# Phase 4 vector stream: regrouping of the second activation quantisation's scale arithmetic between the `largest` and `requant` stages

A Trainium2 kernel in raw Bass, reviewed for correctness before it was run.

## The reference

~~~python
import numpy as np
import jax
import jax.numpy as jnp
def _softmax(x, axis=-1):
    return jax.nn.softmax(x, axis=axis)
def _gelu(x):
    return jax.nn.gelu(x, approximate=True)
def _silu(x):
    return jax.nn.silu(x)
def _sigmoid(x):
    return jax.nn.sigmoid(x)
def _layernorm(x, axis=-1, eps=1e-05):
    m = jnp.mean(x, axis=axis, keepdims=True)
    v = jnp.var(x, axis=axis, keepdims=True)
    return (x - m) / jnp.sqrt(v + eps)
def _scatter_add(tgt, idx, src, axis=0):
    return tgt.at[idx].add(src)
def _segment_sum(src, seg, n):
    return jax.ops.segment_sum(src, seg, n)
kernel_name = 'mk_xattn_ffn_d2_seqx_r8_40024c'
def setup_inputs(seed: int=0):
    np.random.seed(seed)
    _w = jnp.asarray
    def _rec_inputs():
        import jax
        import jax.numpy as jnp
        _rk = jax.random.key(seed)
        x = -0.0002928 + 1 * jax.random.normal(jax.random.fold_in(_rk, 1), (64, 64, 128), jnp.float32)
        _lenS = 64 - jax.random.randint(jax.random.fold_in(_rk, 7), (64,), 0, max(1, 64 // 4) + 1, jnp.int32)
        _lenS2 = 64 - jax.random.randint(jax.random.fold_in(_rk, 8), (64,), 0, max(1, 64 // 4) + 1, jnp.int32)
        _ctx_512P = jax.random.normal(jax.random.fold_in(_rk, 11), (64, 16, 64), jnp.float32)
        _ctx_512c = jax.random.dirichlet(jax.random.fold_in(_rk, 511), 0.3 * jnp.ones((16,), jnp.float32), (64, 64))
        _ctx_512t = jnp.einsum('bsk,bkd->bsd', _ctx_512c, _ctx_512P)
        _ctx_512t = _ctx_512t * jax.lax.rsqrt(jnp.mean(jnp.square(_ctx_512t)) + 1e-12) * 0.953939
        ctx_512 = -1.52775e-05 + 0.999936 * (_ctx_512t + 0.3 * jax.random.normal(jax.random.fold_in(_rk, 611), (64, 64, 64), jnp.float32))
        itok_BxS2xS_0_7 = jax.random.randint(jax.random.fold_in(_rk, 12), (64, 64, 64), 0, 8, jnp.int32)
        return (x, ctx_512, itok_BxS2xS_0_7)
    x, ctx_512, itok_BxS2xS_0_7 = _rec_inputs()
    def _L0_xattn_setup():
        import jax, jax.numpy as jnp
        import numpy as np
        NUM_HEADS = 16
        HEAD_DIM = 64
        Q_DIM = 128
        KV_DIM = 64
        INNER = NUM_HEADS * HEAD_DIM
        key = jax.random.key(seed)
        ks = jax.random.split(key, 7)
        B, N, M = (32, 128, 256)
        q = jax.random.normal(ks[0], (B, N, Q_DIM), dtype=jnp.float32)
        kv = jax.random.normal(ks[1], (B, M, KV_DIM), dtype=jnp.float32)
        Wq = jax.random.normal(ks[2], (Q_DIM, INNER), dtype=jnp.float32) / np.sqrt(Q_DIM)
        Wk = jax.random.normal(ks[3], (KV_DIM, INNER), dtype=jnp.float32) / np.sqrt(KV_DIM)
        Wv = jax.random.normal(ks[4], (KV_DIM, INNER), dtype=jnp.float32) / np.sqrt(KV_DIM)
        Wo = jax.random.normal(ks[5], (INNER, Q_DIM), dtype=jnp.float32) / np.sqrt(INNER)
        bo = jax.random.normal(ks[6], (Q_DIM,), dtype=jnp.float32) * 0.01
        return {'q': q, 'kv': kv, 'Wq': Wq, 'Wk': Wk, 'Wv': Wv, 'Wo': Wo, 'bo': bo}
    _L0_xattn_all = _L0_xattn_setup()
    _L0_xattn_in = {k: v for k, v in _L0_xattn_all.items() if k in ('Wq', 'Wk', 'Wv', 'Wo', 'bo')}
    del _L0_xattn_all
    def _L0_ffn_setup():
        import jax, jax.numpy as jnp
        import numpy as np
        E, K = (8, 4)
        B, S, D = (4, 128, 128)
        H = D * 2 * 4 // 3
        def _swiglu(u, w1, w2, w3):
            h = jnp.einsum('...d,hd->...h', u, w1)
            v = jnp.einsum('...d,hd->...h', u, w2)
            return jnp.einsum('...h,dh->...d', jax.nn.sigmoid(h) * h * v, w3)
        key = jax.random.key(seed)
        ks = jax.random.split(key, 9)
        std = 0.02
        return {'x': jax.random.normal(ks[0], (B, S, D), jnp.float32), 'Wg': jax.random.normal(ks[1], (E, D), jnp.float32) * std, 'routing_bias': jnp.zeros((E,), jnp.float32), 'W1': jax.random.normal(ks[2], (E, H, D), jnp.float32) * std, 'W2': jax.random.normal(ks[3], (E, H, D), jnp.float32) * std, 'W3': jax.random.normal(ks[4], (E, D, H), jnp.float32) * std, 'Ws1': jax.random.normal(ks[5], (H, D), jnp.float32) * std, 'Ws2': jax.random.normal(ks[6], (H, D), jnp.float32) * std, 'Ws3': jax.random.normal(ks[7], (D, H), jnp.float32) * std}
    _L0_ffn_all = _L0_ffn_setup()
    _L0_ffn_in = {k: v for k, v in _L0_ffn_all.items() if k in ('Wg', 'routing_bias', 'W1', 'W2', 'W3', 'Ws1', 'Ws2', 'Ws3')}
    del _L0_ffn_all
    def _L1_xattn_setup():
        import jax, jax.numpy as jnp
        import numpy as np
        key = jax.random.key(seed)
        k1, k2, k3, k4, k5 = jax.random.split(key, 5)
        B, K, S, E, I, D = (4, 2, 64, 8, 128, 256)
        x = jax.random.normal(k1, (B, S, I), dtype=jnp.float32)
        weights = jax.random.uniform(k2, (B, K, S), dtype=jnp.float32)
        ensembles = jax.random.randint(k3, (B, K, S), 0, E, dtype=jnp.int64)
        lim1 = float(np.sqrt(6.0 / (D + I)))
        proj_in = jax.random.uniform(k4, (E, D, I), dtype=jnp.float32, minval=-lim1, maxval=lim1)
        proj_out = jax.random.uniform(k5, (E, I, D), dtype=jnp.float32, minval=-lim1, maxval=lim1)
        return {'x': x, 'weights': weights, 'ensembles': ensembles, 'proj_in': proj_in, 'proj_out': proj_out}
    _L1_xattn_all = _L1_xattn_setup()
    _L1_xattn_in = {k: v for k, v in _L1_xattn_all.items() if k in ('proj_in', 'proj_out')}
    del _L1_xattn_all
    def _L1_ffn_setup():
        import jax, jax.numpy as jnp
        import numpy as np
        HIDDEN = 128
        INNER = 512
        def _weight_quant(w):
            scale = 1.0 / jnp.clip(jnp.mean(jnp.abs(w)), 1e-05)
            wq = jnp.clip(jnp.round(w * scale), -1.0, 1.0) / scale
            return w + jax.lax.stop_gradient(wq - w)
        def _act_quant(x):
            scale = 127.0 / jnp.clip(jnp.max(jnp.abs(x), axis=-1, keepdims=True), 1e-05)
            xq = jnp.clip(jnp.round(x * scale), -128.0, 127.0) / scale
            return x + jax.lax.stop_gradient(xq - x)
        def _bitlinear(x, w):
            return jnp.einsum('bsi,oi->bso', _act_quant(x), _weight_quant(w))
        key = jax.random.key(seed)
        k0, k1, k2, k3 = jax.random.split(key, 4)
        x = jax.random.normal(k0, (4, 256, HIDDEN), dtype=jnp.float32)
        w_gate = jax.random.normal(k1, (INNER, HIDDEN), dtype=jnp.float32) / np.sqrt(HIDDEN)
        w_up = jax.random.normal(k2, (INNER, HIDDEN), dtype=jnp.float32) / np.sqrt(HIDDEN)
        w_down = jax.random.normal(k3, (HIDDEN, INNER), dtype=jnp.float32) / np.sqrt(INNER)
        return {'x': x, 'w_gate': w_gate, 'w_up': w_up, 'w_down': w_down}
    _L1_ffn_all = _L1_ffn_setup()
    _L1_ffn_in = {k: v for k, v in _L1_ffn_all.items() if k in ('w_gate', 'w_up', 'w_down')}
    del _L1_ffn_all
    return {'x': x, 'ctx_512': ctx_512, 'itok_BxS2xS_0_7': itok_BxS2xS_0_7, 'L0_xattn_Wq': _L0_xattn_in['Wq'], 'L0_xattn_Wk': _L0_xattn_in['Wk'], 'L0_xattn_Wv': _L0_xattn_in['Wv'], 'L0_xattn_Wo': _L0_xattn_in['Wo'], 'L0_xattn_bo': _L0_xattn_in['bo'], 'L0_ffn_Wg': _L0_ffn_in['Wg'], 'L0_ffn_routing_bias': _L0_ffn_in['routing_bias'], 'L0_ffn_W1': _L0_ffn_in['W1'], 'L0_ffn_W2': _L0_ffn_in['W2'], 'L0_ffn_W3': _L0_ffn_in['W3'], 'L0_ffn_Ws1': _L0_ffn_in['Ws1'], 'L0_ffn_Ws2': _L0_ffn_in['Ws2'], 'L0_ffn_Ws3': _L0_ffn_in['Ws3'], 'L1_xattn_proj_in': _L1_xattn_in['proj_in'], 'L1_xattn_proj_out': _L1_xattn_in['proj_out'], 'L1_ffn_w_gate': _L1_ffn_in['w_gate'], 'L1_ffn_w_up': _L1_ffn_in['w_up'], 'L1_ffn_w_down': _L1_ffn_in['w_down']}
def reference(x, ctx_512, itok_BxS2xS_0_7, L0_xattn_Wq, L0_xattn_Wk, L0_xattn_Wv, L0_xattn_Wo, L0_xattn_bo, L0_ffn_Wg, L0_ffn_routing_bias, L0_ffn_W1, L0_ffn_W2, L0_ffn_W3, L0_ffn_Ws1, L0_ffn_Ws2, L0_ffn_Ws3, L1_xattn_proj_in, L1_xattn_proj_out, L1_ffn_w_gate, L1_ffn_w_up, L1_ffn_w_down):
    import jax
    import jax.numpy as jnp
    def _L0_xattn_ref(q, kv, Wq, Wk, Wv, Wo, bo):
        import jax, jax.numpy as jnp
        import numpy as np
        NUM_HEADS = 16
        HEAD_DIM = 64
        Q_DIM = 128
        KV_DIM = 64
        INNER = NUM_HEADS * HEAD_DIM
        B, N, _ = q.shape
        M = kv.shape[1]
        scale = HEAD_DIM ** (-0.5)
        qh = (q @ Wq).reshape(B, N, NUM_HEADS, HEAD_DIM).transpose(0, 2, 1, 3)
        kh = (kv @ Wk).reshape(B, M, NUM_HEADS, HEAD_DIM).transpose(0, 2, 1, 3)
        vh = (kv @ Wv).reshape(B, M, NUM_HEADS, HEAD_DIM).transpose(0, 2, 1, 3)
        scores = jnp.einsum('bhnd,bhmd->bhnm', qh, kh) * scale
        attn = jax.nn.softmax(scores, axis=-1)
        out = jnp.einsum('bhnm,bhmd->bhnd', attn, vh)
        out = out.transpose(0, 2, 1, 3).reshape(B, N, INNER)
        return out @ Wo + bo
    def _L0_ffn_ref(x, Wg, routing_bias, W1, W2, W3, Ws1, Ws2, Ws3):
        import jax, jax.numpy as jnp
        import numpy as np
        E, K = (8, 4)
        B, S, D = (4, 128, 128)
        H = D * 2 * 4 // 3
        def _swiglu(u, w1, w2, w3):
            h = jnp.einsum('...d,hd->...h', u, w1)
            v = jnp.einsum('...d,hd->...h', u, w2)
            return jnp.einsum('...h,dh->...d', jax.nn.sigmoid(h) * h * v, w3)
        gate = jnp.einsum('bsd,ed->bse', x, Wg) + routing_bias
        _, top_idx = jax.lax.top_k(gate, K)
        mask = jax.nn.one_hot(top_idx, E, dtype=gate.dtype).sum(-2)
        masked_gate = jnp.where(mask > 0, gate, -jnp.inf)
        probs = jax.nn.softmax(masked_gate, axis=-1)
        weights = probs * mask
        out = _swiglu(x, Ws1, Ws2, Ws3)
        h1 = jnp.einsum('bsd,ehd->ebsh', x, W1)
        h2 = jnp.einsum('bsd,ehd->ebsh', x, W2)
        eo = jnp.einsum('ebsh,edh->ebsd', jax.nn.sigmoid(h1) * h1 * h2, W3)
        out = out + jnp.einsum('ebsd,bse->bsd', eo, weights)
        return out
    def _L1_xattn_ref(x, weights, ensembles, proj_in, proj_out):
        import jax, jax.numpy as jnp
        import numpy as np
        E = proj_in.shape[0]
        h = jax.nn.relu(jnp.einsum('edi,bsi->bsed', proj_in, x))
        o = jnp.einsum('eid,bsed->bsei', proj_out, h)
        onehot = jax.nn.one_hot(ensembles, E, dtype=x.dtype)
        gate = jnp.einsum('bks,bkse->bse', weights, onehot)
        return jnp.einsum('bsei,bse->bsi', o, gate)
    def _L1_ffn_ref(x, w_gate, w_up, w_down):
        import jax, jax.numpy as jnp
        import numpy as np
        HIDDEN = 128
        INNER = 512
        def _weight_quant(w):
            scale = 1.0 / jnp.clip(jnp.mean(jnp.abs(w)), 1e-05)
            wq = jnp.clip(jnp.round(w * scale), -1.0, 1.0) / scale
            return w + jax.lax.stop_gradient(wq - w)
        def _act_quant(x):
            scale = 127.0 / jnp.clip(jnp.max(jnp.abs(x), axis=-1, keepdims=True), 1e-05)
            xq = jnp.clip(jnp.round(x * scale), -128.0, 127.0) / scale
            return x + jax.lax.stop_gradient(xq - x)
        def _bitlinear(x, w):
            return jnp.einsum('bsi,oi->bso', _act_quant(x), _weight_quant(w))
        gate = jax.nn.silu(_bitlinear(x, w_gate))
        up = _bitlinear(x, w_up)
        return _bitlinear(gate * up, w_down)
    x = x + _L0_xattn_ref(_layernorm(x, axis=-1), ctx_512, L0_xattn_Wq, L0_xattn_Wk, L0_xattn_Wv, L0_xattn_Wo, L0_xattn_bo)
    x = x + _L0_ffn_ref(_layernorm(x, axis=-1), L0_ffn_Wg, L0_ffn_routing_bias, L0_ffn_W1, L0_ffn_W2, L0_ffn_W3, L0_ffn_Ws1, L0_ffn_Ws2, L0_ffn_Ws3)
    x = x + _L1_xattn_ref(_layernorm(x, axis=-1), ctx_512, itok_BxS2xS_0_7, L1_xattn_proj_in, L1_xattn_proj_out)
    x = x + _L1_ffn_ref(_layernorm(x, axis=-1), L1_ffn_w_gate, L1_ffn_w_up, L1_ffn_w_down)
    return x
_drawn_inputs = setup_inputs
def setup_inputs(seed=0):
    import zlib
    import numpy as np
    out = dict(_drawn_inputs(seed))
    spreads = {'L0_ffn_routing_bias': (0.0, 0.8)}
    factors = {'L0_xattn_bo': 6.28,
     'L0_ffn_Wg': 8.0,
     'L0_ffn_W1': 8.0,
     'L0_ffn_W2': 8.0,
     'L0_ffn_W3': 8.0,
     'L0_ffn_Ws1': 6.921,
     'L0_ffn_Ws2': 6.826,
     'L0_ffn_Ws3': 6.819,
     'L1_ffn_w_gate': 3.4,
     'L1_ffn_w_up': 3.291,
     'L1_ffn_w_down': 3.286}
    for name, (base, spread) in spreads.items():
        noise = np.random.default_rng([zlib.crc32(name.encode()), seed]).standard_normal(out[name].shape)
        drawn = base * np.exp(spread * noise) if base else spread * noise
        out[name] = jnp.asarray(drawn.astype(out[name].dtype))
    for name, factor in factors.items():
        out[name] = (out[name] * factor).astype(out[name].dtype)
    return out
~~~

## The kernel before

This version passed the check below.

Parts that the change does not touch are left out, as marked.

~~~python
import concourse.bass as bass
from concourse import mybir
from contextlib import ExitStack
fp32 = mybir.dt.float32
f32r = mybir.dt.float32r
bf16 = mybir.dt.bfloat16
int32 = mybir.dt.int32
ALU = mybir.AluOpType
ACT = mybir.ActivationFunctionType
AX = mybir.AxisListType
B, S, D = 64, 64, 128
DC = 64
TOK = B * S
P = 128
TILES = TOK // P
CT = 4
CHUNKS = TILES // CT
CW = CT * P
BPT = P // S
HEADS, HD = 16, 64
HP = HEADS // 2
E0, H0 = 9, D * 2 * 4 // 3
ER = E0 - 1
TOPK = 4
MAIN = H0 // P
REST = H0 - MAIN * P
RU = -(-E0 * REST // P)
NU0 = E0 * MAIN + RU
REST_LAST = E0 * REST - (RU - 1) * P
REST_PIECES = [[(e, max(0, m * P - e * REST), min(REST, (m + 1) * P - e * REST) - max(0, m * P - e * REST),
# ... lines 31 to 34 left out
EPS = 1e-5
ROUND = 1.5 * 2.0 ** 23
# ... lines 37 to 48 left out
class Ring:
    def __init__(self, banks, full, free, mid=None):
        self.banks, self.full, self.free, self.mid = banks, full, free, mid
    def bank(self, k):
# ... lines 53 to 63 left out
def kernel_program(nc, x, ctx_in, itok, Wq, Wk, Wv, Wo, bo, Wg, rbias, W1, W2, W3, Ws1, Ws2, Ws3,
                   p_in, p_out, w_gate, w_up, w_down, out, phases=4):
    top = ExitStack()
    with top:
        def sb(stack, name, shape, dt=fp32):
            return stack.enter_context(nc.sbuf_tensor(name, shape, dt))
        def sem(stack, name):
            return stack.enter_context(nc.semaphore(name))
        X = sb(top, "X", [P, TILES, D])
        MV = sb(top, "MV", [P, TILES, 2])
# ... lines 74 to 80 left out
        bank = [top.enter_context(nc.psum_tensor(f"bank{i}", [P, 512], fp32)) for i in range(8)]
        x_t = x.rearrange("b s d -> (b s) d").rearrange("(t p) d -> p t d", p=P)
        out_t = out.rearrange("b s d -> (b s) d").rearrange("(t p) d -> p t d", p=P)
        def residual(dve, me, got, c):
            part = X[:, bass.ds(c * CT, CT), :]
            me.done(dve.tensor_tensor(part, got[:, :].rearrange("p (t d) -> p t d", t=CT), part, ALU.add))
        def statistics(dve, me, bs, ag, c, free=None):
            me.wait()
            for j in range(CT):
                ins = dve.bn_stats(bs[:, j, :], X[:, c * CT + j, :])
                if j == 0 and free is not None:
                    ins.then_inc(free, 1)
                else:
# ... lines 94 to 99 left out
        def finish_deviation(stack, tag):
            dev = sb(stack, f"dev{tag}", [P, TILES])
            s_var, s_dev = sem(stack, f"s_var{tag}"), sem(stack, f"s_dev{tag}")
            def variance(dve):
                dve.tensor_scalar(dev[:, :], MV[:, :, 1], EPS, None, ALU.add).then_inc(s_var, 1)
            def on_vector(dve, me):
                dve.wait_ge(s_dev, 1)
# ... lines 107 to 112 left out
        def normalise(dve, me, st, xn, c, signal):
            me.done(dve.tensor_copy(st[:, :, :], MV[:, bass.ds(c * CT, CT), :]))
            me.wait()
            for j in range(CT):
                ins = dve.tensor_scalar(xn[:, j, :], X[:, c * CT + j, :], st[:, j, 0:1], st[:, j, 1:2],
                                        ALU.subtract, ALU.mult)
            ins.then_inc(signal, 1)
        p1 = ExitStack()
        with p1:
            GH, GL = (sb(p1, n, [P, HP, P], f32r) for n in ("GH", "GL"))
            VH, VL = (sb(p1, n, [P, HP, P], f32r) for n in ("VH", "VL"))
# ... lines 124 to 244 left out
            with ExitStack() as st1:
                XH, XL = (sb(st1, n, [P, CW], f32r) for n in ("XH", "XL"))
                QH, QL = (sb(st1, n, [P, HP, CW], f32r) for n in ("QH", "QL"))
                QB = sb(st1, "QB", [P, HP, CW], bf16)
                CH, CL = (sb(st1, n, [P, CT * BPT, P], f32r) for n in ("CH", "CL"))
                CB = sb(st1, "CB", [P, CT * BPT, P], bf16)
                PT = sb(st1, "PT", [P, HP, P])
                On = sb(st1, "On", [P, HEADS, HD])
                OH, OL = (sb(st1, n, [P, HP, CW], f32r) for n in ("OH", "OL"))
# ... lines 254 to 260 left out
                R = Ring(bank[0:2], sem(st1, "r_full"), sem(st1, "r_free"), sem(st1, "r_high"))
                A = Ring(bank[2:4], sem(st1, "scores_full"), sem(st1, "scores_free"))
                T = Ring(bank[4:6], sem(st1, "scoresT_full"), sem(st1, "scoresT_free"), sem(st1, "query_high"))
                O = Ring(bank[6:8], sem(st1, "o_full"), sem(st1, "o_free"))
# ... lines 265 to 269 left out
                Q_ORDER = (1, 3, 0, 5, 2, 7, 4, 6)
                TQ, RQ = (1, 3, 5, 7, 4, 6), (0, 2)
                GRP = [(0, 3), (3, 6), (6, HP)]
# ... lines 273 to 329 left out
                def start_order(do):
# ... lines 331 to 337 left out
                    do("max", 1, 0, 3, 0)
                def run(eng, do, clear=lambda: None):
                    start_order(do)
                    chunk_order(0, True, True, do)
# ... lines 342 to 346 left out
                with nc.Block() as block:
# ... lines 348 to 393 left out
                    def _(pe):
                        def do(stage, j, base, k, c, needs=None):
# ... lines 396 to 410 left out
                            elif stage == "query":
                                if j == Q_ORDER[0]:
                                    R.wait_read(pe, needs)
                                K = T if j in TQ else R
# ... lines 415 to 498 left out
                    def _(act):
# ... lines 500 to 506 left out
                        def do(stage, j, base, k, c, needs=None):
# ... lines 508 to 514 left out
                            elif stage == "query":
                                K = T if j in TQ else R
# ... lines 517 to 534 left out
                    def _(pool):
                        pool.memset(one[:, :, :], 1.0).then_inc(s_one, 1)
                        pool.wait_ge(s_one, 1)
                        def do(stage, j, base, k, c, needs=None):
                            n = base + k
                            if stage == "norm":
# ... lines 541 to 544 left out
                            elif stage == "ctxT":
                                R.wait_mid(pool, n + 1)
                                pool.tensor_tensor(CB[:, :, :], raw(CH[:, :, :]), one[:, :, :].to_broadcast([P, CT * BPT, P]), ALU.mult).then_inc(s_cb, 1)
                            elif stage == "query":
                                if j in TQ:
                                    pool.wait_ge(T.mid, len(TQ) * c + TQ.index(j) + 1)
                                else:
                                    R.wait_mid(pool, n)
                                pool.tensor_tensor(QB[:, j, :], raw(QH[:, j, :]), one[:, 0, :].to_broadcast([P, CW]), ALU.mult).then_inc(s_qb, 1)
                        run(pool, do)
                    @block.vector
                    def _(dve):
# ... lines 557 to 560 left out
                        def low(hi, lo, k, n, width=512, heads=1):
# ... lines 562 to 565 left out
                            dve.tensor_tensor(lo, got, raw(hi), ALU.subtract).then_inc(R.free, 1)
                        def do(stage, j, base, k, c, needs=None):
                            n = base + k
                            if stage == "norm":
# ... lines 570 to 599 left out
                            elif stage == "pv":
# ... lines 601 to 606 left out
                                dve.tensor_tensor(On[:, 2 * h0:2 * h1, :], got[:, :, 0:HD],
                                                  rd[:, 2 * h0:2 * h1].rearrange("p (h a) -> p h a", a=1).to_broadcast([P, w, HD]),
                                                  ALU.mult).then_inc(O.free, 1)
                            elif stage == "back":
                                O.wait_full(dve, n)
# ... lines 612 to 619 left out
        def turn_weights(name, st, s_in, loads, items, dev, gates, load, ternary=None):
# ... lines 621 to 623 left out
            K = Ring(bank[0:6], sem(st, name + "_full"), sem(st, name + "_free"), sem(st, name + "_high"))
# ... lines 625 to 667 left out
        HALF = 64
        def experts_phase(tag, st, NU, up, down, rows, weighted, gates):
            glu = len(up(0)) == 2
            NS = max(w for w in weighted if w is not None) + 1
            NG = sum(w is not None for w in weighted)
            user = [[u for u in range(NU) if weighted[u] == s] for s in range(NS)]
            HD = 3 if glu else 4
            LAG, TURN = (3, 1) if glu else (4, 2)
            AHEAD = 5
            NORM, NORMT = (9, 12) if glu else (10, 13)
            assert NU % HD == 0 and NU % 4 == 0 and NS % 2 == 0 and CHUNKS % 2 == 0
            XH, XL = ([sb(st, f"{n}{tag}{q}", [P, CW], f32r) for q in range(2)] for n in ("XH", "XL"))
            xn, stt = sb(st, "xn" + tag, [P, CT, D]), sb(st, "stt" + tag, [P, CT, 2])
            bs, ag = sb(st, "bs" + tag, [P, CT, 6]), sb(st, "ag" + tag, [P, CT, 2])
            act1 = sb(st, "act1" + tag, [P, 2, CW]) if glu else None
            hid = sb(st, "hid" + tag, [P, HD, CW])
            HH, HL = (sb(st, n + tag, [P, HD, CW], f32r) for n in ("HH", "HL"))
            WB = sb(st, "WB" + tag, [P, 2, CW])
# ... lines 686 to 688 left out
            EO = Ring(bank[4:6], None, sem(st, "eo_free" + tag))
            R = Ring(bank[6:7], sem(st, "r_full" + tag), sem(st, "r_free" + tag), sem(st, "r_high" + tag))
            WBK = Ring(bank[7:8], sem(st, "wb_full" + tag), sem(st, "wb_free" + tag))
            s_me, s_xn, s_gated, s_hi, s_lo, s_down = (
                sem(st, n + tag) for n in ("me", "x_normal", "hidden_weighted", "h_high", "h_low", "down_done"))
            RI = gates.items
# ... lines 695 to 701 left out
            def gated(c, u):
                return c * NG + sum(w is not None for w in weighted[:u + 1])
            def order(c, q, first, last, do):
                def past(stage, u):
# ... lines 706 to 709 left out
                for v in range(NU):
# ... lines 711 to 733 left out
                    if not last:
# ... lines 735 to 738 left out
                        for stage, step, i in gates.stages:
                            if v == step:
                                do(stage, r_item(c, i), c + 1, 1 - q)
            def run(eng, do, clear=lambda: None):
                do("norm", 0, 0, 0)
                do("normT", 0, 0, 0)
# ... lines 745 to 763 left out
            with nc.Block() as block:
                @block.tensor
                def _(pe):
                    def do(stage, v, c, q):
                        n = c * NU + v
                        if stage == "up":
                            if v == 0:
                                R.wait_read(pe, x_item(c))
                            for i, (hi, lo) in enumerate(up(v)):
                                U = (U1, U2)[i]
# ... lines 774 to 807 left out
                def _(act):
# ... lines 809 to 812 left out
                    def do(stage, v, c, q):
# ... lines 814 to 824 left out
                        elif stage == "hidden":
                            m = rows(v)
                            wait_count(act, s_down, n + 1 - HD)
                            if weighted[v] is None:
                                U2.wait_read(act, n)
                            else:
# ... lines 831 to 851 left out
                def _(pool):
                    def do(stage, v, c, q):
                        if stage == "up" and weighted[v] is not None:
                            m, s = rows(v), weighted[v]
                            (U2 if glu else U1).wait_read(pool, c * NU + v)
                            WBK.wait_read(pool, c * NS + s)
                            pool.tensor_tensor(hid[0:m, v % HD, :], hid[0:m, v % HD, :], WB[0:m, s % 2, :],
                                               ALU.mult).then_inc(s_gated, 1)
                    run(pool, do)
                @block.vector
                def _(dve):
# ... lines 863 to 865 left out
                    def do(stage, v, c, q):
                        n = c * NU + v
                        if stage == "up" and glu:
# ... lines 869 to 872 left out
                            dve.tensor_tensor(hid[0:m, v % HD, :], U2.bank(v)[0:m, :], act1[0:m, v % 2, :],
                                              ALU.mult).then_inc(U2.free, 1)
                        elif stage == "hidden":
                            m = rows(v)
# ... lines 877 to 898 left out
        class Router:
# ... lines 900 to 983 left out
            def rank(self, dve, me, R, n):
# ... lines 985 to 1003 left out
                me.done(dve.tensor_tensor(self.eq[:, :, :, :], self.eq[:, :, :, :],
                                          self.lower[:, :, :].rearrange("p (a e) f -> p a e f", a=1).to_broadcast(wide), ALU.mult))
                me.wait()
                me.done(dve.tensor_tensor(self.gt[:, :, :, :], self.gt[:, :, :, :], self.eq[:, :, :, :], ALU.add))
# ... lines 1008 to 1010 left out
            def weigh(self, dve, me, c):
                ex = self.ex
                dve.wait_ge(self.s_exp, c + 1)
                me.done(dve.scalar_tensor_tensor(self.w0[:, :, :], self.w0[:, :, :], float(TOPK), ex[:, :, :], ALU.is_lt, ALU.mult))
                me.wait()
                me.done(dve.tensor_reduce(self.total[:, :], self.w0[:, :, :], AX.X, ALU.add))
# ... lines 1017 to 1019 left out
                for a in range(2):
                    ins = dve.tensor_tensor(self.wtok[:, :, a, 1:1 + ER], self.w0[:, :, :],
                                            self.total[:, :].rearrange("p (t a) -> p t a", a=1).to_broadcast([P, CT, ER]),
                                            ALU.mult)
                    if a:
                        ins.then_inc(self.s_wtok, 1)
        class Gates:
# ... lines 1027 to 1072 left out
            def mask(self, dve, e, c, WBK):
# ... lines 1074 to 1080 left out
                dve.scalar_tensor_tensor(self.masked[:, e % 4, :], names, float(e), raw(self.chl[:, c, :]),
                                         ALU.is_equal, ALU.mult).then_inc(self.s_mask, 1)
        pin_n = sb(top, "pin_n", [P, E1 * D1 // P, D])
        pout_n = sb(top, "pout_n", [D, E1, D1])
        q_n = [sb(top, "wgate_n", [P, I1 // P, D]), sb(top, "wup_n", [P, I1 // P, D]), sb(top, "wdown_n", [D, I1])]
        s_w1 = sem(top, "s_w1")
        if phases >= 2:
            with ExitStack() as st2:
# ... lines 1089 to 1118 left out
                down2 = lambda u: (W3H[0:rows(u), u, :], W3L[0:rows(u), u, :])
                weighted = [None] * MAIN + [e for e in range(ER) for _ in range(MAIN)] + [ER + m for m in range(RU)]
                experts_phase("2", st2, NU0, up2, down2, rows, weighted, gates)
        NQ = 3
        class Ternary:
# ... lines 1124 to 1130 left out
            def on_gpsimd(self, pool):
# ... lines 1132 to 1134 left out
                for n in range(NQ):
                    pool.tensor_scalar(self.wt[:, n, :], self.nat[n], self.scale[:, n:n + 1], ROUND,
                                       ALU.mult, ALU.add).then_inc(self.s_round, 1)
            def sums(self, pe):
                pe.wait_ge(self.s_one, 1)
# ... lines 1140 to 1158 left out
            def on_vector(self, dve):
# ... lines 1160 to 1164 left out
                dve.wait_ge(self.s_sum, 1)
                me.done(dve.tensor_scalar(self.mean[:, :], bank[6][:, 0:NQ], 1.0 / (I1 * D), 1e-5, ALU.mult, ALU.max))
                me.wait()
                dve.reciprocal(self.scale[:, :], self.mean[:, :]).then_inc(self.s_scale, 1)
                me.done(dve.tensor_scalar(mean127[:, :], self.mean[:, :], 1.0 / 127.0, None, ALU.mult))
                me.wait()
            def clip(self, dve):
                for n in range(NQ):
                    dve.wait_ge(self.s_round, n + 1)
                    dve.tensor_scalar(self.wt[:, n, :], self.wt[:, n, :], -ROUND, 1.0, ALU.add, ALU.min).then_inc(self.s_clip, 1)
                    dve.wait_ge(self.s_clip, n + 1)
                    dve.tensor_scalar(self.wi[:, n, :], self.wt[:, n, :], -1.0, None, ALU.max).then_inc(self.s_wi, 1)
        WQ, mean127 = [sb(top, n, [P, 4, P], bf16) for n in ("WQg", "WQu", "WQd")], sb(top, "mean127", [P, NQ])
        if phases >= 3:
            with ExitStack() as st3:
                PIH, PIL = (sb(st3, n, [D, E1 * D1], f32r) for n in ("PIH", "PIL"))
                POH, POL = (sb(st3, n, [P, E1 * D1 // P, D], f32r) for n in ("POH", "POL"))
                items = []
                for u in range(0, E1 * D1 // P, 4):
                    items.append(([(i * P, P, pin_n[:, u + i, :]) for i in range(4)], D, 4 * P,
                                  PIH[:, u * P:(u + 4) * P], PIL[:, u * P:(u + 4) * P]))
                    flat = lambda w: w[:, u:u + 4, :].rearrange("p u d -> p (u d)")
                    items.append(([(i * D, D, pout_n[:, (u + i) // 2, (u + i) % 2 * P:((u + i) % 2 + 1) * P]) for i in range(4)],
                                  P, 4 * D, flat(POH), flat(POL)))
                gates, dev = Gates(st3), finish_deviation(st3, "3")
                with ExitStack() as st:
                    turn_weights("k1", st, s_w1, 5, items, dev, gates, gates.load, Ternary(st))
                experts_phase("3", st3, E1 * D1 // P, lambda u: [(PIH[:, u * P:(u + 1) * P], PIL[:, u * P:(u + 1) * P])],
                              lambda u: (POH[:, u, :], POL[:, u, :]), lambda u: P, [u * P // D1 for u in range(E1 * D1 // P)], gates)
        if phases >= 4:
            with ExitStack() as st4:
                xn, stt = sb(st4, "xn4", [P, CT, D]), sb(st4, "stt4", [P, CT, 2])
                shift = sb(st4, "shift", [P, 1, 1])
                xr, xq = sb(st4, "xr4", [P, CT, D]), sb(st4, "xq4", [P, CT, D], bf16)
                xqT = sb(st4, "xqT", [D, CT, P], bf16)
                a1, r1, dg, du = (sb(st4, n, [P, CT]) for n in ("a1", "r1", "dg", "du"))
                sg, pr = sb(st4, "sg", [P, 2, I1]), sb(st4, "pr", [P, CT, I1])
                qr, qb = sb(st4, "qr", [P, CT, I1]), sb(st4, "qb", [P, CT, I1], bf16)
                qT = sb(st4, "qT", [P, CT, I1], bf16)
                a2, r2, dd = (sb(st4, n, [P, CT]) for n in ("a2", "r2", "dd"))
                dve_var, dve_dev, act_dev = finish_deviation(st4, "4")
                G = Ring(bank[0:2], sem(st4, "gate_full"), sem(st4, "gate_free"))
                U = Ring(bank[2:4], sem(st4, "up_full"), sem(st4, "up_free"))
                T = Ring(bank[4:6], sem(st4, "turn_full"), sem(st4, "turn_free"))
                Y = Ring(bank[6:7], None, sem(st4, "y_free"))
                XT = Ring(bank[7:8], sem(st4, "xt_full"), sem(st4, "xt_free"))
                s_xn, s_r1, s_mv, s_pool = (sem(st4, n) for n in ("s4_xn", "s4_r1", "s4_mv", "s4_pool"))
                s_me, s_xq, s_dg, s_qr, s_qb, s_down, s_out = (
                    sem(st4, n) for n in ("s4_me", "s4_xq", "s4_dg", "s4_qr", "s4_qb", "s4_down", "s4_out"))
                def body4(c, ups, downs, more, do):
                    for stage, j in (("up", 0), ("up", 1), ("up", 2), ("turn", 0), ("turn", 1), ("up", 3), ("down", 0),
                                     ("turn", 2), ("down", 1), ("turn", 3), ("down", 2), ("down", 3)):
                        if stage == "up" and ups:
                            do(stage, j, c)
                        elif stage != "up" and downs:
                            do(stage, j, c - 1)
                        if (stage, j) == ("up", 1) and more:
                            do("quant", 0, c + 1)
                    if more:
                        do("scales", 0, c + 1)
                    if ups:
                        do("largest", 0, c)
                    if downs:
                        do("add", 0, c - 1)
                    if more:
                        do("xT", 0, c + 1)
                    if ups:
                        do("requant", 0, c)
                def run4(eng, do, clear=lambda: None):
                    do("quant", 0, 0)
                    do("scales", 0, 0)
                    do("xT", 0, 0)
                    body4(0, True, False, True, do)
                    clear()
                    with eng.Fori(1, CHUNKS - 1) as c:
                        body4(c, True, True, True, do)
                        clear()
                    body4(CHUNKS - 1, True, True, False, do)
                    body4(CHUNKS, False, True, False, do)
                def positive(eng, sem_, value):
                    if not (isinstance(value, int) and value <= 0):
                        eng.wait_ge(sem_, value)
                with nc.Block() as block:
                    @block.sync
                    def _(sp):
                        def store(c):
                            Y.wait_read(sp, c)
                            sp.dma_start(out_t[:, bass.ds(c * CT, CT), :], X[:, bass.ds(c * CT, CT), :]).then_inc(s_out, 16)
                        store(0)
                        with sp.Fori(1, CHUNKS) as c:
                            store(c)
                        sp.wait_ge(s_out, 16 * CHUNKS)
                    @block.tensor
                    def _(pe):
                        def do(stage, j, c):
                            n = c * CT + j
                            if stage == "xT":
                                pe.wait_ge(s_xq, c + 1)
                                XT.wait_free(pe, c)
                                for q in range(CT):
                                    ins = pe.transpose(XT.bank(0)[:, q * 64:(q + 1) * 64].bitcast(bf16), xq[:, q, :], identb[:, :])
                                ins.then_inc(XT.full, 1)
                            elif stage == "up":
                                if j == 0:
                                    XT.wait_read(pe, c)
                                for R_, w in ((G, WQ[0]), (U, WQ[1])):
                                    R_.wait_free(pe, n)
                                    pe.matmul(R_.bank(j)[:, :], xqT[:, j, :], w[:, :, :].rearrange("p k i -> p (k i)"),
                                              start=True, stop=True).then_inc(R_.full, 1)
                            elif stage == "turn":
                                pe.wait_ge(s_qb, n + 1)
                                T.wait_free(pe, n)
                                for k in range(4):
                                    ins = pe.transpose(T.bank(j)[:, k * 64:(k + 1) * 64].bitcast(bf16),
                                                       qb[:, j, k * P:(k + 1) * P], identb[:, :])
                                ins.then_inc(T.full, 1)
                            elif stage == "down":
                                T.wait_read(pe, n)
                                if j == 0:
                                    Y.wait_free(pe, c)
                                for k in range(4):
                                    ins = pe.matmul(Y.bank(0)[:, j * D:(j + 1) * D], qT[:, j, k * P:(k + 1) * P], WQ[2][:, k, :],
                                                    start=(k == 0), stop=(k == 3))
                                ins.then_inc(s_down, 1)
                        run4(pe, do)
                    @block.scalar
                    def _(act):
                        act_dev(act)
                        act.sem_inc(G.free, 2)
                        act.sem_inc(T.free, 2)
                        act.sem_inc(XT.free, 1)
                        def do(stage, j, c):
                            n = c * CT + j
                            if stage == "xT":
                                positive(act, U.full, c * CT)
                                XT.wait_full(act, c)
                                act.copy(xqT[:, :, :].rearrange("p t d -> p (t d)"), XT.bank(0)[:, 0:256].bitcast(bf16)).then_inc(XT.free, 1)
                            elif stage == "up":
                                if j == 0:
                                    act.wait_ge(s_dg, c + 1)
                                U.wait_free(act, n)
                                G.wait_full(act, n)
                                act.activation(sg[:, j % 2, :], G.bank(j)[:, :], ACT.Silu, scale=dg[:, j:j + 1]).then_inc(G.free, 1)
                            elif stage == "turn":
                                act.wait_ge(s_qr, n + 1)
                                act.activation(qb[:, j, :], qr[:, j, :], ACT.Copy, bias=-ROUND).then_inc(s_qb, 1)
                            elif stage == "down":
                                act.wait_ge(s_down, n + 1)
                                T.wait_full(act, n)
                                act.copy(qT[:, j, :], T.bank(j)[:, 0:256].bitcast(bf16)).then_inc(T.free, 1)
                        run4(act, do)
                    @block.gpsimd
                    def _(pool):
                        me = Self(pool, s_pool)
                        wide = lambda ap: ap.to_broadcast([P, CT, D])
                        me.done(pool.memset(shift[:, :, :], ROUND))
                        me.wait()
                        def do(stage, j, c):
                            if stage != "quant":
                                return
                            if isinstance(c, int) and c == 0:
                                pool.wait_ge(s_mv, 1)
                            positive(pool, s_r1, c)
                            part = bass.ds(c * CT, CT)
                            me.done(pool.tensor_tensor(xn[:, :, :], X[:, part, :], wide(MV[:, part, 0:1]), ALU.subtract))
                            me.wait()
                            pool.tensor_tensor(xn[:, :, :], xn[:, :, :], wide(MV[:, part, 1:2]), ALU.mult).then_inc(s_xn, 1)
                            pool.wait_ge(s_r1, c + 1)
                            me.done(pool.tensor_tensor(xr[:, :, :], xn[:, :, :],
                                                       wide(r1[:, :].rearrange("p (t a) -> p t a", a=1)), ALU.mult))
                            me.wait()
                            me.done(pool.tensor_tensor(xr[:, :, :], xr[:, :, :], wide(shift[:, 0:1, :]), ALU.add))
                            positive(pool, XT.full, c)
                            me.wait()
                            pool.tensor_tensor(xq[:, :, :], xr[:, :, :], wide(shift[:, 0:1, :]), ALU.subtract).then_inc(s_xq, 1)
                        run4(pool, do, me.clear)
                        me.wait()
                    @block.vector
                    def _(dve):
                        me = Self(dve, s_me)
                        dve.sem_inc(U.free, 2)
                        dve.sem_inc(Y.free, 1)
                        dve_var(dve)
                        dve.sem_inc(s_down, CT)
                        dve_dev(dve, me)
                        dve.sem_inc(s_mv, 1)
                        def do(stage, j, c):
                            n = c * CT + j
                            if stage == "quant":
                                dve.wait_ge(s_xn, c + 1)
                                me.done(dve.tensor_reduce(a1[:, :], xn[:, :, :], AX.X, ALU.max, apply_absolute_value=True))
                                me.wait()
                                me.done(dve.tensor_scalar(a1[:, :], a1[:, :], 1e-5, None, ALU.max))
                                me.wait()
                                me.done(dve.reciprocal(r1[:, :], a1[:, :]))
                                me.wait()
                                dve.tensor_scalar(r1[:, :], r1[:, :], 127.0, None, ALU.mult).then_inc(s_r1, 1)
                            elif stage == "scales":
                                positive(dve, U.free, c * CT + (0 if isinstance(c, int) and c == 0 else 2))
                                dve.tensor_scalar(dg[:, :], a1[:, :], mean127[:, 0:1], None, ALU.mult).then_inc(s_dg, 1)
                                me.done(dve.tensor_scalar(du[:, :], a1[:, :], mean127[:, 1:2], None, ALU.mult))
                                me.wait()
                            elif stage == "up":
                                G.wait_read(dve, n)
                                U.wait_full(dve, n)
                                positive(dve, s_qr, n - CT + 1)
                                dve.scalar_tensor_tensor(pr[:, j, :], U.bank(j)[:, :], du[:, j:j + 1], sg[:, j % 2, :],
                                                         ALU.mult, ALU.mult).then_inc(U.free, 1)
                            elif stage == "largest":
                                U.wait_read(dve, n + CT - 1)
                                me.done(dve.tensor_reduce(a2[:, :], pr[:, :, :], AX.X, ALU.max, apply_absolute_value=True))
                            elif stage == "requant":
                                me.wait()
                                me.done(dve.tensor_scalar(a2[:, :], a2[:, :], 1e-5, None, ALU.max))
                                me.wait()
                                me.done(dve.reciprocal(r2[:, :], a2[:, :]))
                                me.done(dve.tensor_scalar(dd[:, :], a2[:, :], mean127[:, 2:3], None, ALU.mult))
                                me.wait()
                                me.done(dve.tensor_scalar(r2[:, :], r2[:, :], 127.0, None, ALU.mult))
                                me.wait()
                                positive(dve, s_qb, n)
                                for q in range(CT):
                                    dve.tensor_scalar(qr[:, q, :], pr[:, q, :], r2[:, q:q + 1], ROUND,
                                                      ALU.mult, ALU.add).then_inc(s_qr, 1)
                            elif stage == "add":
                                dve.wait_ge(s_down, n + 2 * CT)
                                for q in range(CT):
                                    ins = dve.scalar_tensor_tensor(X[:, n + q, :], Y.bank(0)[:, q * D:(q + 1) * D], dd[:, q:q + 1],
                                                                   X[:, n + q, :], ALU.mult, ALU.add)
                                ins.then_inc(Y.free, 1)
                        run4(dve, do, me.clear)
                        me.wait()
        if phases < 4:
            with ExitStack() as fin:
                s_out = sem(fin, "s_out")
                with nc.Block() as block:
                    @block.sync
                    def _(sp):
                        for q in range(4):
                            n = TILES // 4
                            sp.dma_start(out_t[:, q * n:(q + 1) * n, :], X[:, q * n:(q + 1) * n, :]).then_inc(s_out, 16)
                        sp.wait_ge(s_out, 64)
_INS = ["x", "ctx_512", "itok_BxS2xS_0_7", "L0_xattn_Wq", "L0_xattn_Wk", "L0_xattn_Wv", "L0_xattn_Wo", "L0_xattn_bo",
        "L0_ffn_Wg", "L0_ffn_routing_bias", "L0_ffn_W1", "L0_ffn_W2", "L0_ffn_W3", "L0_ffn_Ws1", "L0_ffn_Ws2",
        "L0_ffn_Ws3", "L1_xattn_proj_in", "L1_xattn_proj_out", "L1_ffn_w_gate", "L1_ffn_w_up", "L1_ffn_w_down"]
def kernel(**inputs):
    import numpy as np
    import concourse.bacc as bacc
    from concourse.bass_utils import run_bass_kernel_spmd
    nc = bacc.Bacc("TRN2", target_bir_lowering=False, num_devices=1)
    arrays, args = {}, []
    for name in _INS:
        a = np.ascontiguousarray(inputs[name])
        arrays[f"in_{name}"] = a
        args.append(nc.dram_tensor(f"in_{name}", a.shape, mybir.dt.from_np(a.dtype), kind="ExternalInput").ap())
    args.append(nc.dram_tensor("out_0", (B, S, D), fp32, kind="ExternalOutput").ap())
    kernel_program(nc, *args)
    return run_bass_kernel_spmd(nc, [arrays], core_ids=[0]).results[0]["out_0"]
~~~

## The change

The final phase quantises the gated hidden activations per token: it takes the largest magnitude, clamps it, inverts it and multiplies by 127 before rounding. The change moves the clamp, the reciprocal and the multiply into the `largest` stage, ahead of `add` for the previous chunk. VectorE then does this short dependent chain while the down projection finishes, and `requant` can start its wide multiplies sooner. The dequantisation factor `dd` stays in `requant`, because `add` for the previous chunk still needs the old value.

~~~diff
--- before.py
+++ after.py
@@ -1372,17 +1372,17 @@
                                                          ALU.mult, ALU.mult).then_inc(U.free, 1)
                             elif stage == "largest":
                                 U.wait_read(dve, n + CT - 1)
                                 me.done(dve.tensor_reduce(a2[:, :], pr[:, :, :], AX.X, ALU.max, apply_absolute_value=True))
-                            elif stage == "requant":
                                 me.wait()
                                 me.done(dve.tensor_scalar(a2[:, :], a2[:, :], 1e-5, None, ALU.max))
                                 me.wait()
                                 me.done(dve.reciprocal(r2[:, :], a2[:, :]))
-                                me.done(dve.tensor_scalar(dd[:, :], a2[:, :], mean127[:, 2:3], None, ALU.mult))
                                 me.wait()
                                 me.done(dve.tensor_scalar(r2[:, :], r2[:, :], 127.0, None, ALU.mult))
+                            elif stage == "requant":
                                 me.wait()
+                                me.done(dve.tensor_scalar(dd[:, :], a2[:, :], mean127[:, 2:3], None, ALU.mult))
                                 positive(dve, s_qb, n)
                                 for q in range(CT):
                                     dve.tensor_scalar(qr[:, q, :], pr[:, q, :], r2[:, q:q + 1], ROUND,
                                                       ALU.mult, ALU.add).then_inc(s_qr, 1)
~~~

## The check

The check is the build for the chip, then a run in the instruction-level simulator with its race detector on. The run must end, and the outputs must be finite and agree with the reference within bounds. The ways it can end:

A. it passes
B. a data race: two accesses to the same memory (SBUF, PSUM or DRAM) that nothing orders, a PSUM bank conflict among them
C. a semaphore race: a wait that different increments can meet, or an increment or clear that is not ordered with a wait and can change what the wait sees
D. deadlock or hang: instructions wait on each other for ever, whether the build finds the cycle, the simulator stops, or the run times out
E. NaN or inf turns up in an output or on the way
F. wrong values: finite, but they differ from the reference by more than the check allows
G. a read of memory that was never written or still holds another tile's data, or an access out of bounds
H. the build refuses the kernel: no space, an operand or instruction that the hardware rules do not allow, or a check of the builder such as low-precision accumulation
I. the chip stops the program with an error

## The review, before the run

The DVE order in a steady `body4` trip is: the `up` stages with `quant(c+1)` among them, then `scales(c+1)`, `largest(c)`, `add(c-1)`, `requant(c)`. The arithmetic is unchanged. What changes is which self-waits lie between instructions.

**`r2`, moved ahead of `add`.** Its old readers are the `qr` multiplies of `requant(c-1)`. In `up`, `positive(dve, s_qr, n - CT + 1)` with j=3 waits for s_qr ≥ 4c, so all four are complete. Its new readers follow `requant`'s opening `me.wait()`, which covers the ×127. Safe.

**`a2`.** Reduce, clamp and reciprocal are separated by `me.wait()`. `dd` reads `a2` after another. The next reduce follows `up`'s s_qr waits, and `dd` precedes those `qr` instructions in the queue. Safe.

**`dd` value and read-after-write.** `add(c-1)` runs before `requant(c)` writes `dd`, so it sees the right chunk's factors. The wait after the `dd` write is gone. In trips up to CHUNKS-1, the next `largest` or `quant` supplies one. In `body4(CHUNKS, False, True, False)` only `add` runs, and the chain is `qr` → s_qr → ACT `qb` → PE transpose → `qT` → down matmul → `s_down`. The kernel already relies on in-order completion within an engine (`ins.then_inc(signal, 1)` on the last of four), so that chain covers `dd`. `add(c)` needs 4c+8: the initial CT plus 4(c+1). Counts are fine.

**`dd` write-after-read: the least trusted place.** `add(c-1)` issues four `scalar_tensor_tensor` reading `dd[:, q:q+1]`. Only the last one signals, and it signals `Y.free`, which VectorE never waits on here.

Before the change, `requant` then issued the `a2` clamp and did `me.wait()` on it. That clamp stood behind `add` in the queue, so its completion proved `add` complete before `dd` was overwritten. Now the last `me.done` before `requant`'s `me.wait()` is the `r2` ×127, issued in `largest` ahead of `add`. The wait can be satisfied while the `add` instructions are in flight. The very next instruction is `me.done(dve.tensor_scalar(dd[:, :], ...))`.

So from trip c=1 on, the read of `dd` and its overwrite have only queue order between them. The rest of the phase does not treat queue order as enough. `positive(dve, s_qr, n - CT + 1)` makes VectorE wait on its own semaphore solely before overwriting `pr`, which only VectorE reads. `positive(dve, U.free, ...)` in `scales` does the same for `du`. No visible same-engine overwrite in the old phase 4 lacks such a wait. A race detector that asks for these will report `dd`.

**Self semaphore at the loop edge.** `dd`'s increment is now outstanding when `me.clear` runs after `body4(0, ...)` and after each loop trip. Formerly every `me.done` had been waited by then. If `clear` waits first, this is harmless; if it clears bare, it is a semaphore race. Its body is not shown.

**Other checks.**
- The `s_qr`, `s_qb`, `U.free`, `Y.free` and `s_down` increments are unchanged, so no cycle is added. `largest` waits only on its own finished work.
- PSUM banks, shapes and dtypes are untouched. `mean127` is ready from phase 3. The 1e-5 clamp still precedes the reciprocal, so there is no inf.
- On ordered hardware the values would match. The fault, if reported, is one of ordering.

Chances: A 0.25, B 0.56, C 0.14, D 0.01, E 0.01, F 0.02, G 0.005, H 0.005, I 0.00.

Forecast: B

## The result

The version failed with a data race.

~~~text
RaceCondition: Single-core race (core 0)
WRITE(dd) without proper synchronization with prior op READ(dd) which is DVE instruction #1728, but this WRITE is only synchronized with DVE instructions through #1727.
Prior Instruction I-10660 : DVE TensorScalarPtr out=[dt.float32@X_set:R[DVE_tmp_10658][[4096, 128], [1, 128]]] in=[dt.float32@bank6_set:[[512, 128], [1, 128]], dt.float32@dd_set:[[4, 128], [1, 1]], dt.float32@X_set:R[DVE_tmp_10658][[4096, 128], [1, 128]]] op0=AluOpType.mult reverse0=False op1=AluOpType.add reverse1=False apply_transpose=False is_tensor_scalar_addr=False is_scalar_tensor_tensor=True is_tensor_tensor_scan=False negate_second_output=False 
Current Instruction I-10689 : DVE TensorScalarPtr wait:S[s4_me]>=8 out=[dt.float32@dd_set:[[4, 128], [1, 4]]] in=[dt.float32@a2_set:[[4, 128], [1, 4]], dt.float32@mean127_set+2:[[3, 128], [1, 1]]] op0=AluOpType.mult reverse0=False op1=AluOpType.bypass reverse1=False apply_transpose=False is_tensor_scalar_addr=False is_scalar_tensor_tensor=False is_tensor_tensor_scan=False negate_second_output=False  update:S[s4_me]++1
~~~

## The repair

A later version passed the same check. Against the failing version:

~~~diff
--- before.py
+++ after.py
@@ -1374,18 +1374,20 @@
                                 U.wait_read(dve, n + CT - 1)
                                 me.done(dve.tensor_reduce(a2[:, :], pr[:, :, :], AX.X, ALU.max, apply_absolute_value=True))
                                 me.wait()
                                 me.done(dve.tensor_scalar(a2[:, :], a2[:, :], 1e-5, None, ALU.max))
                                 me.wait()
                                 me.done(dve.reciprocal(r2[:, :], a2[:, :]))
                                 me.wait()
                                 me.done(dve.tensor_scalar(r2[:, :], r2[:, :], 127.0, None, ALU.mult))
                             elif stage == "requant":
+                                if not (isinstance(c, int) and c == 0):
+                                    dve.wait_ge(Y.free, c + 1)
                                 me.wait()
                                 me.done(dve.tensor_scalar(dd[:, :], a2[:, :], mean127[:, 2:3], None, ALU.mult))
                                 positive(dve, s_qb, n)
                                 for q in range(CT):
                                     dve.tensor_scalar(qr[:, q, :], pr[:, q, :], r2[:, q:q + 1], ROUND,
                                                       ALU.mult, ALU.add).then_inc(s_qr, 1)
                             elif stage == "add":
                                 dve.wait_ge(s_down, n + 2 * CT)
                                 for q in range(CT):
~~~

## Why

The fault is a write after read on `dd` within VectorE, opened by moving the clamp, reciprocal and ×127 from `requant` into `largest`.

In a steady `body4` trip, VectorE's tail is `largest(c)`, `add(c-1)`, `requant(c)`. `add(c-1)` issues four `scalar_tensor_tensor` that read `dd[:, q:q+1]`. `requant(c)` then overwrites all of `dd`.

In the version that passed, `requant` issued the `a2` clamp with `me.done` after `add` and then did `me.wait()`. The clamp stood behind the four adds in the same queue, so its completion also covered them. `dd` was written only after that wait.

In the failing version the clamp sits in `largest`, ahead of `add`. The `me.wait()` that opens `requant` therefore looks back past `add`. The numbers match the message:
- The `me.done` calls of one loop trip before `requant` are three in `quant` (reduce, clamp, reciprocal), one in `scales` (`du`) and four in `largest` (reduce, clamp, reciprocal, ×127). That makes eight.
- The current instruction carries `wait:S[s4_me]>=8`, so the eighth, the ×127 issued before `add`, is all the wait proves. This takes the count to start at zero in each trip, as the printed 8 suggests.
- "only synchronized with DVE instructions through #1727" fits that instruction being #1727, and the unsynchronised reader is #1728.

The reader prints `bank6_set` and `dd_set` without an offset, which is q = 0, the first of the four adds. `X` is addressed through a register, so this is the `add` inside the `Fori`. `body4(0, True, False, True, do)` runs no `add`, so the first loop trip is the first place where the pair can occur.

The repair adds, at the head of `requant`, `dve.wait_ge(Y.free, c + 1)` for every chunk but 0. `Y.free` gets 1 from `dve.sem_inc(Y.free, 1)` and one more from the last instruction of each `add`. Before `requant(c)`, `add(0)` to `add(c-1)` have been issued, so the full count is c + 1. Reaching it means that the last add of chunk c-1 is complete, and the earlier three with it on an in-order engine.

Chunk 0 has no earlier `add`, hence the guard. No cycle arises, because VectorE waits only for work already ahead in its own queue.

This is a cure: a wait on the completion increment of the last reader now stands before the overwrite. The existing `me.wait()` still covers the ×127 result in `r2`, and for chunk 0 it is the only wait that does, but it does not cover the adds that read `dd`. The move of the scale chain ahead of `add` is kept.

The `me.done` on `dd` is still outstanding when `me.clear` runs, and `dd` still has no `me.wait()` directly after its write. The repaired version keeps both and passes, so neither was a fault under this check. What the evidence does not settle is whether the failing version's values would have been wrong: the run stopped at the race.

## On a chip

Nothing shown settles it. The page "VectorE: DVE Perf Modes" of the Trainium skill reports stale data for a back-to-back read after write on VectorE without a semaphore, but measures no write after read like this one. Harm looks unlikely, because the readers come first in a strict-FIFO queue and the reported reader is followed by three more adds before the write. The fourth add also reads `dd` and stands directly ahead of the write, however, and this was not run on a chip.

## The review in hindsight

The review was right in both cause and letter. The step that decided it was asking which instruction `requant`'s opening `me.wait()` covers after the move: "Now the last `me.done` before `requant`'s `me.wait()` is the `r2` ×127, issued in `largest` ahead of `add`." It also explained why the old order was safe, through the clamp's place behind `add`, and noted that the adds signal only `Y.free`, the very semaphore the repair waits on.

It judged whether the detector would object from the kernel's own habit of waiting on VectorE's own semaphores before overwriting `pr` and `du`, which was sound evidence.

It did not work out the self-semaphore's value. Counting the `me.done` calls gives a wait for 8, with the eighth issued before `add`, which would have put a number on the claim. Its suspicion about an increment outstanding at `me.clear` was rightly left open, since that body is left out above. The repaired version keeps that order and passes.

## What to carry to other kernels

When instructions that signal a self-semaphore move earlier in a queue, recheck every later wait on it. Such a wait proves nothing about instructions of that queue issued after the last increment it counts, and an instruction may have been ordering unrelated readers merely by standing behind them. For each buffer overwritten on the same engine that read it, where that engine completes its instructions in order, find the completion increment issued at or after the last read and the wait on it before the write, or an explicit drain between the two. In this run the race detector did not accept queue order alone for a write after read on VectorE.
